# Reordering the end of the first graph layer: the fast-path decision, the source-column permutation and the last dense stores

A Trainium2 kernel in raw Bass, reviewed for correctness before it was run.

## The reference

~~~python
import numpy as np
import jax
import jax.numpy as jnp
def _softmax(x, axis=-1):
    return jax.nn.softmax(x, axis=axis)
def _gelu(x):
    return jax.nn.gelu(x, approximate=True)
def _silu(x):
    return jax.nn.silu(x)
def _sigmoid(x):
    return jax.nn.sigmoid(x)
def _layernorm(x, axis=-1, eps=1e-05):
    m = jnp.mean(x, axis=axis, keepdims=True)
    v = jnp.var(x, axis=axis, keepdims=True)
    return (x - m) / jnp.sqrt(v + eps)
def _scatter_add(tgt, idx, src, axis=0):
    return tgt.at[idx].add(src)
def _segment_sum(src, seg, n):
    return jax.ops.segment_sum(src, seg, n)
kernel_name = 'mk_gnn_preln_d2_gnn_r64_59b6d0'
def setup_inputs(seed: int=0):
    np.random.seed(seed)
    _w = jnp.asarray
    def _rec_inputs():
        import jax
        import jax.numpy as jnp
        _gk = jax.random.key(seed)
        x = -0.000202 + 1 * jax.random.normal(jax.random.fold_in(_gk, 1), (100000, 64), jnp.float32)
        src = jax.random.randint(jax.random.fold_in(_gk, 2), (50000,), 0, 100000, jnp.int32)
        dst = jax.random.randint(jax.random.fold_in(_gk, 3), (50000,), 0, 100000, jnp.int32)
        _o = jnp.argsort(dst, stable=True)
        src = src[_o]
        dst = dst[_o]
        edge_attr_32 = -5.16925e-05 + 1.00005 * jax.random.normal(jax.random.fold_in(_gk, 13), (50000, 32), jnp.float32)
        return (x, src, dst, edge_attr_32)
    x, src, dst, edge_attr_32 = _rec_inputs()
    def _L0_gnn_setup():
        import jax, jax.numpy as jnp
        import numpy as np
        N_NODES = 100000
        N_EDGES = 50000
        EDGE_OUT = 32
        HID = 128
        NODE_OUT = 64
        N_GRAPHS = 16
        key = jax.random.key(seed)
        ks = jax.random.split(key, 9)
        x = jax.random.normal(ks[0], (N_NODES, 64), dtype=jnp.float32)
        edge_index = jax.random.randint(ks[1], (2, N_EDGES), 0, N_NODES, dtype=jnp.int64)
        edge_attr = jax.random.normal(ks[2], (N_EDGES, EDGE_OUT), dtype=jnp.float32)
        u = jax.random.normal(ks[3], (N_GRAPHS, 1), dtype=jnp.float32)
        batch = jnp.sort(jax.random.randint(ks[4], (N_NODES,), 0, N_GRAPHS, dtype=jnp.int64))
        d_in = 3 * EDGE_OUT + 1
        W1 = jax.random.normal(ks[5], (d_in, HID), dtype=jnp.float32) / np.sqrt(d_in)
        b1 = jnp.zeros((HID,), dtype=jnp.float32)
        W2 = jax.random.normal(ks[6], (HID, NODE_OUT), dtype=jnp.float32) / np.sqrt(HID)
        b2 = jnp.zeros((NODE_OUT,), dtype=jnp.float32)
        return {'x': x, 'edge_index': edge_index, 'edge_attr': edge_attr, 'u': u, 'batch': batch, 'W1': W1, 'b1': b1, 'W2': W2, 'b2': b2}
    _L0_gnn_all = _L0_gnn_setup()
    _L0_gnn_in = {k: v for k, v in _L0_gnn_all.items() if k in ('u', 'W1', 'b1', 'W2', 'b2')}
    del _L0_gnn_all
    def _L1_gnn_setup():
        import jax, jax.numpy as jnp
        import numpy as np
        N_NODES = 100000
        key = jax.random.key(seed)
        k1, k2, k3, k4, k5 = jax.random.split(key, 5)
        feat = jax.random.normal(k1, (N_NODES, 64), dtype=jnp.float32)
        W = jax.random.normal(k2, (64, 64), dtype=jnp.float32) * 0.125
        b = jax.random.normal(k3, (64,), dtype=jnp.float32) * 0.01
        E = 25000
        src = jax.random.randint(k4, (E,), 0, N_NODES, dtype=jnp.int32)
        dst = jax.random.randint(k5, (E,), 0, N_NODES, dtype=jnp.int32)
        return {'feat': feat, 'W': W, 'b': b, 'src': src, 'dst': dst}
    _L1_gnn_all = _L1_gnn_setup()
    _L1_gnn_in = {k: v for k, v in _L1_gnn_all.items() if k in ('W', 'b')}
    del _L1_gnn_all
    return {'x': x, 'src': src, 'dst': dst, 'edge_attr_32': edge_attr_32, 'L0_gnn_u': _L0_gnn_in['u'], 'L0_gnn_W1': _L0_gnn_in['W1'], 'L0_gnn_b1': _L0_gnn_in['b1'], 'L0_gnn_W2': _L0_gnn_in['W2'], 'L0_gnn_b2': _L0_gnn_in['b2'], 'L1_gnn_W': _L1_gnn_in['W'], 'L1_gnn_b': _L1_gnn_in['b']}
def reference(x, src, dst, edge_attr_32, L0_gnn_u, L0_gnn_W1, L0_gnn_b1, L0_gnn_W2, L0_gnn_b2, L1_gnn_W, L1_gnn_b):
    import jax
    import jax.numpy as jnp
    def _L0_gnn_ref(x, edge_index, edge_attr, u, batch, W1, b1, W2, b2):
        import jax, jax.numpy as jnp
        import numpy as np
        N_NODES = 100000
        N_EDGES = 50000
        EDGE_OUT = 32
        HID = 128
        NODE_OUT = 64
        N_GRAPHS = 16
        N = x.shape[0]
        row = edge_index[0]
        seg_sum = jax.ops.segment_sum(edge_attr, row, num_segments=N)
        seg_max = jax.ops.segment_max(edge_attr, row, num_segments=N)
        cnt = jax.ops.segment_sum(jnp.ones((edge_attr.shape[0], 1), edge_attr.dtype), row, num_segments=N)
        seg_mean = seg_sum / jnp.maximum(cnt, 1.0)
        seg_max = jnp.where(cnt > 0, seg_max, 0.0)
        h = jnp.concatenate([seg_sum, seg_max, seg_mean, u[batch]], axis=1)
        h = jax.nn.relu(h @ W1 + b1)
        return h @ W2 + b2
    def _L1_gnn_ref(feat, W, b, src, dst):
        import jax, jax.numpy as jnp
        import numpy as np
        N_NODES = 100000
        agg = jax.ops.segment_sum(feat[src], dst, num_segments=feat.shape[0])
        h = agg @ W.T + b
        return jax.nn.relu(h)
    edge_index = jnp.stack([src, dst])
    batch0 = jnp.zeros((100000,), jnp.int32)
    h = jnp.maximum(_layernorm(x, axis=-1), 0.0)
    x = x + _L0_gnn_ref(h, edge_index, edge_attr_32, L0_gnn_u, batch0, L0_gnn_W1, L0_gnn_b1, L0_gnn_W2, L0_gnn_b2)
    h = jnp.maximum(_layernorm(x, axis=-1), 0.0)
    x = x + _L1_gnn_ref(h, L1_gnn_W, L1_gnn_b, src, dst)
    return x
_drawn_inputs = setup_inputs
def setup_inputs(seed=0):
    import zlib
    import numpy as np
    out = dict(_drawn_inputs(seed))
    spreads = {'L0_gnn_b1': (0.0, 0.1), 'L0_gnn_b2': (0.0, 0.1)}
    factors = {'L1_gnn_b': 8.0}
    for name, (base, spread) in spreads.items():
        noise = np.random.default_rng([zlib.crc32(name.encode()), seed]).standard_normal(out[name].shape)
        drawn = base * np.exp(spread * noise) if base else spread * noise
        out[name] = jnp.asarray(drawn.astype(out[name].dtype))
    for name, factor in factors.items():
        out[name] = (out[name] * factor).astype(out[name].dtype)
    return out
~~~

## The kernel before

This version passed the check below.

Parts that the change does not touch are left out, as marked.

~~~python
from contextlib import ExitStack
import concourse.bass as bass
from concourse import mybir
F32 = mybir.dt.float32
I32 = mybir.dt.int32
U32 = mybir.dt.uint32
U8 = mybir.dt.uint8
BF16 = mybir.dt.bfloat16
F16 = mybir.dt.float16
ALU = mybir.AluOpType
ACT = mybir.ActivationFunctionType
AX = mybir.AxisListType
P = 128
N = 100000
E = 50000
FE = 32
D = 64
HID = 128
EPS = 1e-5
COLS = 512
POS = P * COLS
BT = 4
BLK = BT * P
BLOCKS = -(-E // BLK)
PAIRS = BLOCKS // 2
STEP = 1024
UNIT = 128
PER = 8
WP = 112
CONST = (126, 127)
AHEAD = 1
REC = 66
KEY = 64
ROW = 4 * REC
GROUPS = 800
SPAN = 12
LAST = BLOCKS * PER
PAD = GROUPS * UNIT
DUMMY = STEP
ROWS = BLOCKS * STEP + DUMMY
HALF_E = E // 2
LOW = 15
SPLIT = 507 * P
LOW_TOP = SPLIT + 255
HIGH_ADD = 2 ** 16 + 256 - SPLIT
BIG = 3.4028e38
XRING = 8
HRING = 2
LEAD = 4
SP_LOADS = (6, 4)
RRING = 4
WRING = 4
ORING = 3
TAIL = 12
SRC_REC, SRC_WIN, SRC_HOT, SRC_EXP, SRC_ADD, SRC_PUT = 1, 3, 5, 6, 7, 9
DST_TAKE, DST_CONV, DST_REC, DST_WIN, DST_HOT, DST_EXP, DST_ADD, DST_PUT = 1, 2, 3, 6, 8, 9, 10, 12
KEY_AT, RSTD_AT = 416, 448
CHOICE = BLOCKS + 3
assert BLOCKS % 2 == 0 and N <= BLOCKS * STEP and PAD % STEP == 0
assert HALF_E < 2 ** LOW and LOW_TOP < 255 * 256 and PAD + HIGH_ADD < 2 ** 17
assert BT * REC <= DUMMY // P * D
assert HRING * STEP <= SPAN * GROUPS // 2
def valid(n):
    return 0 <= n < BLOCKS
def build(nc, x, src, dst, edge_attr, u, W1, b1, W2, b2, W, b, src_keys, dst_keys, src_cols, dst_cols, dst_lines, out):
    T = nc.dram_tensor("node_table", [ROWS, D], F32).ap()
    rows_src = nc.dram_tensor("rows_src", [3, POS], F32).ap()
    rows_dst = nc.dram_tensor("rows_dst", [1, POS], F32).ap()
    recs = [nc.dram_tensor(f"records{s}", [(BLOCKS + 1) * BLK, REC], F32).ap() for s in range(2)]
    with ExitStack() as ctx:
        def sb(name, shape, dt=F32):
            return ctx.enter_context(nc.sbuf_tensor(name, shape, dt))
        def ps(name, shape):
            return ctx.enter_context(nc.psum_tensor(name, shape, F32))
        def sem(name):
            return ctx.enter_context(nc.semaphore(name))
# ... lines 77 to 80 left out
        ident = sb("ident", [P, P])
        one = sb("one", [P, P])
        pos_i = sb("pos_i", [P, COLS], I32)
        pos_f = sb("pos_f", [P, COLS])
# ... lines 85 to 90 left out
        psign = sb("psign", [P, 1])
        eps_t = sb("eps_t", [P, 1])
        shifted = sb("shifted", [P, P + 2])
        node_of_i = sb("node_of_i", [P, STEP], I32)
# ... lines 95 to 133 left out
        row_f = sb("row_f", [1, P])
        rowmax = sb("rowmax", [P, 1])
        pmax = sb("pmax", [1, P + 1])
        carry_p = sb("carry_p", [P, 1])
        dn_f = sb("dn_f", [P, COLS])
        ds_f = sb("ds_f", [P, COLS])
        pair = sb("pair", [P, 2], I32)
        gi = [sb(f"gi{s}", [P, COLS], I32) for s in range(2)]
        share = sb("share", [P, COLS])
        sx = sb("sx", [P, COLS], I32)
        rn = [sb(f"rn{s}", [P, COLS]) for s in range(2)]
        low_node_i = sb("low_node_i", [P, 2], I32)
        low_node = sb("low_node", [P, 1])
        bound = sb("bound", [P, SPAN])
        bound_u = sb("bound_u", [P, SPAN])
        signs = sb("signs", [P, SPAN])
        less = sb("less", [P, SPAN + 1])
        in_group = sb("in_group", [P, SPAN], F16)
        shared = sb("shared", [P, SPAN * GROUPS], F16)
        above = shared[:, :].rearrange("p (k g) -> p k g", g=GROUPS)
        shared_f = shared[:, :].bitcast(F32)
        sign_out = sb("sign_out", [P, COLS])
        over = sb("over", [1, GROUPS])
        over2 = sb("over2", [1, GROUPS])
        start_row = [sb(f"start_row{s}", [1, GROUPS], I32) for s in range(2)]
        start_f = sb("start_f", [1, GROUPS])
        near_f = sb("near_f", [1, GROUPS])
        room = sb("room", [1, GROUPS])
        wrong = sb("wrong", [P, 6])
        wrong1 = sb("wrong1", [P, 1])
        fast = sb("fast", [1, 1], I32)
        xa = [sb(f"xa{b_}", [P, BT, D]) for b_ in range(XRING)]
        source_i = sb("source_i", [P, BT], I32)
        srow_a = sb("srow_a", [P, BT], I32)
        srow_b = sb("srow_b", [P, BT], I32)
        stage_i = sb("stage_i", [P, BT], I32)
        c_rows = [sb(f"c_rows{b_}", [96, 2 * BLK]) for b_ in range(2)]
        feats = [sb(f"feats{b_}", [96, BLK]) for b_ in range(2)]
        carry = sb("carry", [96, 1])
        hid = [sb(f"hid{b_}", [P, BLK]) for b_ in range(2)]
        dn_i, dcol_i = hid[0][:, :].bitcast(I32), hid[1][:, :].bitcast(I32)
        rec = [sb(f"rec{b_}", [P, BT, REC]) for b_ in range(RRING)]
        win = [sb(f"win{b_}", [P, 8, REC]) for b_ in range(WRING)]
        hot0 = [sb(f"oneh{b_}", [P, PER, UNIT]) for b_ in range(HRING)]
        hot1 = [shared_f[:, STEP * b_:STEP * (b_ + 1)].rearrange("p (s n) -> p s n", n=UNIT) for b_ in range(HRING)]
        hots = (hot0, hot1)
        din = [sb(f"din{b_}", [P, 2, BLK]) for b_ in range(2)]
        dout = [sb(f"dout{b_}", [P, 2, BLK]) for b_ in range(ORING)]
        stat = [sb(f"stat{b_}", [P, BT, 6]) for b_ in range(2)]
        mv = [sb(f"mv{b_}", [P, BT, 2]) for b_ in range(2)]
# ... lines 184 to 191 left out
        p_z = [ps(f"p_z{b_}", [P, BLK]) for b_ in range(2)]
        p_m = [ps(f"p_m{b_}", [P, BLK]) for b_ in range(2)]
        p_t = ps("p_t", [P, COLS])
        p_u = ps("p_u", [P, COLS])
        p_e = [[p_t, p_u], [p_t, p_u, p_z[1]]]
        p_d = [[p_m[0]], [p_m[0], p_z[0]]]
        p_s = [(p_t, p_u), p_m]
        s_w = sem("weights_loaded")
        s_const = sem("constants_made")
# ... lines 201 to 204 left out
        s_dplane = sem("dst_planes")
        s_dcols = sem("dst_columns")
        s_drows = sem("dst_source_rows")
        s_bound = sem("bounds_made")
        s_signs = sem("signs_summed")
# ... lines 210 to 216 left out
        s_base = sem("starts_summed")
        s_wrong = sem("wrong_counted")
        s_over = sem("groups_checked")
        s_wsum = sem("wrong_summed")
# ... lines 221 to 283 left out
        def tail_of(m):
            return tail_rows[m - (BLOCKS - TAIL)][:, :]
        def tail_block(table, m):
            return table[STEP * m:STEP * (m + 1), :].rearrange("(p s) d -> p (s d)", p=P)
        def rows_of(table, k):
            return table[STEP * 2 * k:STEP * (2 * k + 2), :].rearrange("(b p t) d -> p b (t d)", b=2, p=P)
        def looped_rows(table, m):
            return table[bass.ds(STEP * m, STEP), :].rearrange("(q p t) d -> p q (t d)", p=P, t=2)
        def buf_rows(tile, b_=0):
# ... lines 293 to 299 left out
        def _(sp):
# ... lines 301 to 314 left out
            sp.dma_start(dcol_i[:, :], dst_cols).then_inc(s_dstl, 16)
            sp.dma_start(gi[1][:, :], src_cols).then_inc(s_dcols, 16)
            sp.dma_start(pair[0:full - 1, :], as_rows(dst[COLS - 1:COLS - 1 + (full - 1) * COLS])[:, 0:2]).then_inc(s_dstl, 16)
            sp.dma_start(pair[full - 1:full, :], as_row(dst[full * COLS - 1:full * COLS + 1])).then_inc(s_dstl, 16)
# ... lines 319 to 328 left out
            store_row(1, hb, 3)
            sp.wait_ge(s_rw, 48)
            def windows(side, m):
                g = BLOCKS * side + m
                starts = start_row[side][0:1, PER * m:PER * m + SP_LOADS[side]]
                _, at = nc.values_load_multi_w_load_instructions(starts, engines=[mybir.EngineType.SP], min_val=0, max_val=E * ROW,
                                                                 skip_runtime_bounds_check_because="each start is a count of rows, lowered to its limit on the chip")
                for n in range(AHEAD + 1) if m == 0 else [min(m + AHEAD, BLOCKS - 1)]:
                    stored = BLOCKS * side + n
                    sp.wait_ge(rec_out[stored % RRING], 16 * (stored // RRING + 1))
                if side == 1 or m == BLOCKS - 1:
                    sp.wait_ge(expanded, g - WRING + 1)
                for q in range(SP_LOADS[side]):
                    sp.dma_start(win[g % WRING][0:WP, q, :].bitcast(U8), window_rows(side, at[q])).then_inc(win_in[g % WRING], 16)
            def load_dense(side, k, table):
                if k >= 2 or side == 1:
                    sp.wait_ge(added, BLOCKS * side + max(2 * k - 2, 0))
                sp.dma_start(din[k % 2][:, :, :], rows_of(table, k)).then_inc(d_in[side][k % 2], 16)
            def store_dense(side, k, table):
                sp.wait_ge(added, BLOCKS * side + 2 * k + 2)
                sp.dma_start(rows_of(table, k), dout[k % ORING][:, :, :]).then_inc(d_out[side][k % ORING], 16)
            for k in range(2):
                for r in range(3):
                    sp.dma_start(c_rows[k][FE * r:FE * (r + 1), :], rows_src[r, 2 * BLK * k:2 * BLK * (k + 1)].partition_broadcast(FE)).then_inc(rows_in[k], 16)
            for n in range(BLOCKS + SRC_PUT + 2):
                if n == SRC_WIN:
                    sp.wait_ge(s_preset, WRING)
                    sp.wait_ge(s_tail, 64)
                    sp.wait_ge(s_start, 1)
                if (n - SRC_HOT) % 2 == 0 and valid(n - SRC_HOT):
                    load_dense(0, (n - SRC_HOT) // 2, x)
                if valid(n - SRC_WIN):
                    windows(0, n - SRC_WIN)
                if (n - SRC_PUT) % 2 == 0 and valid(n - SRC_PUT):
                    store_dense(0, (n - SRC_PUT) // 2, T)
            for b_ in range(ORING):
                sp.wait_ge(d_out[0][b_], 16 * ((PAIRS - 1 - b_) // ORING + 1))
            sp.sem_inc(table_ok, 1)
            sp.wait_ge(s_fast, 1)
            with sp.If(sp.value_load(fast[0:1, 0:1], min_val=0, max_val=1)):
                for m in range(BLOCKS - TAIL, BLOCKS):
                    sp.dma_start(tail_of(m), tail_block(T, m)).then_inc(tail_in, 16)
                def store_tail(m):
                    sp.wait_ge(added, BLOCKS + m + 1)
                    sp.dma_start(tail_block(out, m), tail_of(m)).then_inc(tail_out, 16)
                for n in range(BLOCKS + DST_PUT + 2):
                    if valid(n - DST_WIN):
                        windows(1, n - DST_WIN)
                    if (n - DST_HOT) % 2 == 0 and valid(n - DST_HOT) and (n - DST_HOT) // 2 < ringed[1]:
                        load_dense(1, (n - DST_HOT) // 2, T)
                    if (n - DST_PUT) % 2 == 0 and valid(n - DST_PUT) and (n - DST_PUT) // 2 < ringed[1]:
                        store_dense(1, (n - DST_PUT) // 2, out)
                    if BLOCKS - TAIL <= n - DST_PUT - 1 < BLOCKS:
                        store_tail(n - DST_PUT - 1)
                for b_ in range(ORING):
                    sp.wait_ge(d_out[1][b_], 16 * ((ringed[1] - 1 - b_) // ORING + 1))
                sp.wait_ge(tail_out, 16 * TAIL)
            with sp.Else():
                def dense(side, table, to):
                    def step(n):
                        sp.dma_start(buf_rows(din[0]), looped_rows(table, n)).then_inc(g_dense_in[side], 16)
                        sp.wait_ge(g_dense_ok[side], n + 1)
                        sp.dma_start(looped_rows(to, n), buf_rows(dout[0])).then_inc(g_dense_out[side], 16)
                        sp.wait_ge(g_dense_out[side], 16 * (n + 1))
                        sp.sem_inc(sp_steps, 1)
# ... lines 394 to 419 left out
        def _(pool):
# ... lines 421 to 462 left out
            def gather_attr(n):
                for t in range(BT):
                    if t == 0 and n >= XRING:
                        pool.wait_ge(turned, n - XRING + 1)
                    g.indirect_dma_start(
                        out=xa[n % XRING][:, t, 0:FE], out_offset=None, in_=edge_attr,
                        in_offset=bass.IndirectOffsetOnAxis(ap=gi[0][:, BT * n + t:BT * n + t + 1], axis=0)).then_inc(gathered[n % XRING], 16)
            def gather_x(n):
                k = BLOCKS + n
# ... lines 472 to 474 left out
                for t in range(BT):
# ... lines 476 to 481 left out
                    elif t == 3 and valid(behind - DST_ADD):
                        pool.wait_ge(added, BLOCKS + behind - DST_ADD + 1)
                    g.indirect_dma_start(
                        out=xa[k % XRING][:, t, :], out_offset=None, in_=T,
                        in_offset=bass.IndirectOffsetOnAxis(ap=gi[1][:, BT * n + t:BT * n + t + 1], axis=0)).then_inc(gathered[k % XRING], 16)
            pool.wait_ge(s_gi, 1)
            for n in range(BLOCKS):
# ... lines 489 to 497 left out
            for side, (row, more) in enumerate(((start_f, over), (near_f, over2))):
# ... lines 499 to 508 left out
                if side == 0:
                    link(last)
            last.then_inc(s_over, 1)
            pool.wait_ge(s_fast, 1)
            with pool.If(pool.value_load(fast[0:1, 0:1], min_val=0, max_val=1)):
                pool.wait_ge(s_drows, 1)
                pool.wait_ge(table_ok, 1)
                for n in range(BLOCKS):
                    gather_x(n)
            with pool.Else():
                def scatter(side, table):
                    with g.Fori(0, BLOCKS) as n:
                        pool.wait_ge(g_row_ok[side], n + 1)
# ... lines 522 to 543 left out
        def _(act):
# ... lines 545 to 619 left out
            act.wait_ge(s_pt[0], 15)
            from_columns(gi[0], p_t).then_inc(s_gi, 1)
            act.wait_ge(s_bound, 2)
            count_below(nodef)
# ... lines 624 to 629 left out
            for n in range(BLOCKS + SRC_WIN):
                if valid(n - 1):
                    hidden(n - 1)
                if n % 2 == 0 and n >= 2 and valid(n + 2):
                    load_rows((n + 2) // 2)
                if n == 3:
                    act.wait_ge(s_base, 2)
                    for h, row in enumerate(p_s[0]):
                        last = s.copy(start_f[:, 400 * h:400 * (h + 1)], row[0:1, 0:400])
                    last.then_inc(s_near, 1)
                if valid(n - SRC_REC):
                    record(0, n - SRC_REC)
                    store_rec(0, n - SRC_REC)
                if n == SRC_WIN:
                    act.wait_ge(s_tail, 64)
                    act.wait_ge(s_start, 1)
                if valid(n - SRC_WIN):
                    upper_windows(0, n - SRC_WIN)
            def deviation(n):
                act.wait_ge(var_ok, n + 1)
                s.activation(sd[n % 2][:, :], mv[n % 2][:, :, 1], ACT.Sqrt, bias=eps_t[:, :]).then_inc(sd_ok, 1)
            def take_turned(n):
                act.wait_ge(ht_ok, n + 1)
                s.activation(agg[n % 2][:, :], p_g[n % 2][:, 0:2 * P], ACT.Relu).then_inc(hts_ok, 1)
            act.wait_ge(s_fast, 1)
            with act.If(act.value_load(fast[0:1, 0:1], min_val=0, max_val=1)):
                for n in range(BLOCKS + DST_WIN):
                    if valid(n):
                        deviation(n)
                    if valid(n - DST_TAKE):
                        take_turned(n - DST_TAKE)
                    if valid(n - DST_REC):
                        record(1, n - DST_REC)
                        store_rec(1, n - DST_REC)
                    if valid(n - DST_WIN):
                        upper_windows(1, n - DST_WIN)
            with act.Else():
                with s.Fori(0, BLOCKS) as n:
                    act.wait_ge(g_var, n + 1)
                    s.activation(sd[0][:, :], mv[0][:, :, 1], ACT.Sqrt, bias=eps_t[:, :]).then_inc(g_sd, 1)
                    act.wait_ge(g_norm, n + 1)
                    for t in range(BT):
                        last = s.activation(hn[0][:, t, :], xa[0][:, t, :], ACT.Relu,
# ... lines 673 to 675 left out
        def _(dve):
# ... lines 677 to 704 left out
            def positions():
                v.tensor_copy(pos_f[:, :], pos_i[:, :])
                link(v.tensor_scalar(srcs_i[:, :], pos_i[:, :], DUMMY - 1, None, ALU.bitwise_and))
                link(v.tensor_scalar(dummy_f[:, :], srcs_i[:, :], float(BLOCKS * STEP), None, ALU.add))
                link(v.tensor_scalar(next_pos[:, :], pos_f[:, :], 1.0, None, ALU.add))
            def constant_rows():
                link(v.tensor_scalar(part_f[:, :], c_bc[:, :], ident[:, CONST[0]:CONST[0] + 1], None, ALU.mult))
                link(v.scalar_tensor_tensor(added_rows[:, :], b_bc[:, :], ident[:, CONST[1]:CONST[1] + 1], part_f[:, :], ALU.mult, ALU.add))
                v.tensor_copy(rowmax[:, :], eps_t[:, :]).then_inc(s_wts, 1)
            def bounds(first_node_i):
                link(v.tensor_scalar(low_node_i[:, 0:1], first_node_i, 7, None, ALU.logical_shift_right))
                link(v.tensor_copy(low_node[:, :], low_node_i[:, 0:1]))
                link(v.tensor_scalar(bound_u[:, :], span_f[:, :], low_node[:, 0:1], None, ALU.add))
                v.tensor_scalar(bound[:, :], bound_u[:, :], float(UNIT), UNIT / 2 - 0.5, ALU.mult, ALU.add).then_inc(s_bound, 1)
            def rows_above():
                for k in range(SPAN):
                    v.tensor_scalar(above[:, k, :], group_of[:, :], bound_u[:, k:k + 1], None, ALU.is_gt)
                dve.wait_ge(s_signs, SPAN * 2)
                link(v.tensor_scalar(less[:, 1:SPAN + 1], signs[:, :], 0.5, COLS / 2, ALU.mult, ALU.add))
                v.tensor_tensor(in_group[:, :], less[:, 1:SPAN + 1], less[:, 0:SPAN], ALU.subtract).then_inc(s_above, 1)
            def group_starts():
                dve.wait_ge(s_near, 2)
                v.scalar_tensor_tensor(start_row[0][:, :], start_f[:, :], float(ROW), limit[:, :], ALU.mult, ALU.min).then_inc(s_start, 1)
            def choice():
                dve.wait_ge(s_over, 1)
                v.reduce_sum(wrong[0:1, 0:1], over[:, 0:LAST], AX.X)
                v.reduce_sum(wrong[0:1, 1:2], over2[:, 0:LAST], AX.X)
                v.tensor_scalar(wrong[0:1, 4:5], start_f[:, LAST:LAST + 1], float(E), None, ALU.not_equal)
                link(v.tensor_scalar(wrong[0:1, 5:6], near_f[:, LAST:LAST + 1], float(E), None, ALU.not_equal))
                v.reduce_sum(wrong1[:, :], wrong[:, :], AX.X).then_inc(s_wrong, 1)
                dve.wait_ge(s_wsum, 1)
                v.tensor_scalar(fast[:, :], p_m[1][0:1, 0:1], 0.0, None, ALU.is_equal).then_inc(s_fast, 1)
            def beside_turn(t):
                if t == 0:
                    dve.wait_ge(s_const, 1)
                    dve.wait_ge(s_dstl, 64)
                    bounds(dn_i[:, 0:1])
                elif t == 1:
                    dve.wait_ge(s_dcast, 1)
                    link(v.tensor_tensor(ends[:, 1:COLS], dn_f[:, 1:COLS], dn_f[:, 0:COLS - 1], ALU.is_lt))
                elif t == 3:
                    link(v.reduce_sum(wrong[:, 2:3], ends[:, 1:COLS], AX.X))
                elif t == 6:
                    full = E // COLS
                    v.tensor_tensor(wrong[0:full, 3:4], pair[0:full, 1:2], pair[0:full, 0:1], ALU.is_lt)
                elif t == 4:
                    halves_first()
# ... lines 752 to 757 left out
                elif t == 11:
                    positions()
            def permute(tile, up, down):
                v.tensor_scalar(tm[:, :].bitcast(I32), tile[:, :], 2 ** down - 1, up, ALU.bitwise_and, ALU.logical_shift_left)
                link(v.tensor_scalar(td[:, :].bitcast(I32), tile[:, :], down, 2 ** up - 1, ALU.logical_shift_right, ALU.bitwise_and))
                link(v.scalar_tensor_tensor(tile[:, :], tile[:, :], -1024, tm[:, :].bitcast(I32), ALU.bitwise_and, ALU.bitwise_or))
                link(v.tensor_tensor(tile[:, :], tile[:, :], td[:, :].bitcast(I32), ALU.bitwise_or))
            def encode():
                v.tensor_scalar(td[:, :], node_i[:, :], 2.0, float(HIGH_ADD - LOW_TOP), ALU.mult, ALU.add)
                link(v.tensor_scalar(ka[:, :], node_i[:, :], -1.0, float(LOW_TOP), ALU.mult, ALU.add))
                link(v.scalar_tensor_tensor(tm[:, :], node_i[:, :], float(SPLIT), td[:, :], ALU.is_ge, ALU.mult))
                link(v.tensor_tensor(kb[:, :].bitcast(I32), ka[:, :], tm[:, :], ALU.add))
                link(v.scalar_tensor_tensor(ka[:, :].bitcast(I32), kb[:, :].bitcast(I32), LOW, low_i[:, :], ALU.logical_shift_left, ALU.bitwise_or))
# ... lines 771 to 850 left out
            def decode(side):
                link(v.tensor_scalar(srcs_i[:, :], sorted_in[:, :].bitcast(I32), 2 ** LOW - 1, None, ALU.bitwise_and))
                link(v.scalar_tensor_tensor(gidx_f[:, :], half_a[:, :], float(HALF_E), srcs_i[:, :], ALU.mult, ALU.add))
                v.tensor_scalar(gidx_f[:, :], gidx_f[:, :], float(E - 1), None, ALU.min).then_inc(s_tt[side], 1)
                link(v.tensor_scalar(node_i[:, :].bitcast(U32), sorted_in[:, :].bitcast(U32), LOW, None, ALU.logical_shift_right))
                v.tensor_scalar(nodef[:, :], node_i[:, :], -1.0, float(LOW_TOP), ALU.mult, ALU.add)
# ... lines 857 to 861 left out
                if side == 1:
                    dve.wait_ge(s_pt[side], 15)
                    to_columns(gi[side], p_t).then_inc(s_gi, 1)
            def prepare(side, ka, kb):
                dve.wait_ge(s_pt[side], 16)
# ... lines 867 to 870 left out
                if side == 0:
                    link(v.scalar_tensor_tensor(kb[:, :], tm[:, :], 0.5, pos_f[:, :], ALU.is_lt, ALU.mult))
                    v.reduce_max(rowmax[:, :], kb[:, :], AX.X).then_inc(s_tt[side], 1)
                    v.memset(pmax[:, 0:1], 0.0)
                    link(v.tensor_scalar(td[:, :], tm[:, :], 2.0, -1.0, ALU.mult, ALU.add))
# ... lines 876 to 900 left out
            encode()
            v.tensor_copy(rowmax[:, :], psign[:, :]).then_inc(s_keys, 1)
            sort(s_tt[0], s_pt[0], beside_turn)
            decode(0)
# ... lines 905 to 930 left out
            def onehots(side, m):
                k = BLOCKS * side + m
                if side == 1 and m < HRING:
                    dve.wait_ge(s_preset1, HRING)
                elif side == 1:
                    dve.wait_ge(expanded, k - HRING + 1)
                dve.wait_ge(keys_up, k + 1)
                v.scalar_tensor_tensor(hots[side][m % HRING][0:WP, :, :],
                                       key_at(k).unsqueeze(2).to_broadcast([WP, PER, UNIT]), -float(STEP * m),
                                       node_of[0:WP, :].rearrange("p (s n) -> p s n", n=UNIT), ALU.add, ALU.is_equal).then_inc(hot_ok, 1)
            def add_dense(side, m):
                k, pair_, b_ = BLOCKS * side + m, m // 2, m % 2
                dve.wait_ge(expanded, k + 1)
                if pair_ >= ringed[side]:
                    if m == 2 * ringed[side]:
                        dve.wait_ge(tail_in, 16 * TAIL)
                    v.scalar_tensor_tensor(tail_of(m), p_e[side][m % len(p_e[side])][:, :], 0.0, tail_of(m),
                                           ALU.max, ALU.add).then_inc(added, 1)
                    return
                if b_ == 0:
                    dve.wait_ge(d_in[side][pair_ % 2], 16 * (pair_ // 2 + 1))
                    if pair_ >= ORING:
                        dve.wait_ge(d_out[side][pair_ % ORING], 16 * (pair_ // ORING))
                to = p_e[side][m % len(p_e[side])]
                if side == 0:
                    ins = v.tensor_tensor(dout[pair_ % ORING][:, b_, :], to[:, :], din[pair_ % 2][:, b_, :], ALU.add)
                else:
                    ins = v.scalar_tensor_tensor(dout[pair_ % ORING][:, b_, :], to[:, :], 0.0, din[pair_ % 2][:, b_, :], ALU.max, ALU.add)
                ins.then_inc(added, 1)
            def less_constant(n):
                dve.wait_ge(m_ok, n + 1)
# ... lines 962 to 966 left out
            scale_attr(1)
            for n in range(BLOCKS + SRC_ADD):
                if valid(n):
                    scans(n)
                if valid(n - SRC_ADD):
                    add_dense(0, n - SRC_ADD)
                if valid(n - SRC_HOT):
                    keys_to_psum(0, n - SRC_HOT)
                if valid(n + 2):
                    scale_attr(n + 2)
                if valid(n - SRC_HOT):
                    onehots(0, n - SRC_HOT)
                if valid(n - SRC_REC):
                    less_constant(n - SRC_REC)
                if n == 1:
                    rows_above()
                if n == 3:
                    group_starts()
                if n == BLOCKS + 1:
                    dve.wait_ge(s_dcols, 16)
                    permute(gi[1], 3, 7)
                    v.tensor_copy(rowmax[:, :], eps_t[:, :]).then_inc(s_drows, 1)
                if n == CHOICE:
                    choice()
            dve.wait_ge(table_ok, 1)
            dve.wait_ge(s_fast, 1)
            links = step[0]
            with dve.If(dve.value_load(fast[0:1, 0:1], min_val=0, max_val=1)):
                def moments(n):
                    k = BLOCKS + n
                    dve.wait_ge(gathered[k % XRING], 16 * BT * (k // XRING + 1))
                    for t in range(BT):
                        last = v.bn_stats(stat[n % 2][:, t, :], xa[k % XRING][:, t, :])
                    last.then_inc(stat_ok, 1)
                    dve.wait_ge(stat_ok, n + 1)
                    for t in range(BT):
                        last = v.bn_aggr(mv[n % 2][:, t, :], stat[n % 2][:, t, :])
                    last.then_inc(var_ok, 1)
                def normalize(n):
                    dve.wait_ge(sd_ok, n + 1)
                    up = p_m[1][:, RSTD_AT + BT * (n % 2):RSTD_AT + BT * (n % 2 + 1)]
                    v.reciprocal(up, sd[n % 2][:, :]).then_inc(rstd_ok, 1)
                    dve.wait_ge(rstd_ok, n + 1)
# ... lines 1010 to 1024 left out
            with dve.Else():
                step[0] = links
                dve.wait_ge(s_col, 2)
                def dense(side, row):
                    def step(n):
                        dve.wait_ge(g_dense_in[side], 16 * (n + 1))
                        v.tensor_tensor(dout[0][:, 0, :].rearrange("p (q d) -> p q d", d=D),
                                        din[0][:, 0, :].rearrange("p (q d) -> p q d", d=D),
                                        row[:, :].unsqueeze(1).to_broadcast([P, 2 * BT, D]), ALU.add).then_inc(g_dense_ok[side], 1)
                        dve.wait_ge(g_dense_out[side], 16 * (n + 1))
                        v.tensor_copy(rowmax[:, :], eps_t[:, :])
                    with v.Fori(0, BLOCKS - 1) as n:
                        step(n)
                    step(BLOCKS - 1)
                def stage_rows(side):
                    with v.Fori(0, BLOCKS) as n:
# ... lines 1041 to 1043 left out
                        dve.wait_ge(g_sent[side], 16 * BT * (n + 1))
                        v.tensor_copy(rowmax[:, :], eps_t[:, :])
                permute(sx, 3, 7)
                dense(0, c_bc)
                stage_rows(0)
                v.tensor_copy(carry_p[:, :], eps_t[:, :]).then_inc(g_pad, 1)
                halves_first()
                dve.wait_ge(g_dst_in, 16)
# ... lines 1052 to 1059 left out
                with v.Fori(0, BLOCKS) as n:
                    v.tensor_copy(stage_i[:, :], gi[1][:, bass.ds(BT * n, BT)]).then_inc(g_edge, 1)
                    dve.wait_ge(g_source, 16 * BT * (n + 1))
                    v.tensor_scalar(srow_a[:, :], source_i[:, :], 127, 3, ALU.bitwise_and, ALU.logical_shift_left)
# ... lines 1064 to 1098 left out
        def _(pe):
# ... lines 1100 to 1132 left out
            def index_turns(side):
                pe.wait_ge(s_tt[side], 15)
                turn_columns(p_t, gidx_f).then_inc(s_pt[side], 1)
                pe.wait_ge(s_tt[side], 16)
                mm(p_u[:, 258:259], shifted[:, 0:P], side_out[:, 0:1], start=True, stop=True)
                mm(p_u[:, 259:260], shifted[:, 2:P + 2], side_out[:, 1:2], start=True, stop=True).then_inc(s_pt[side], 1)
            sort_turns(s_tt[0], s_pt[0], between_turns)
            index_turns(0)
            pe.wait_ge(s_tt[0], 17)
            tr(p_u[0:1, 0:P], rowmax[:, :], ident[:, :]).then_inc(s_pt[0], 1)
            pe.wait_ge(s_tt[0], 18)
            mm(p_u[:, 256:257], pmax[0:1, 0:P], one[0:1, 0:1], start=True, stop=True).then_inc(s_pt[0], 1)
            pe.wait_ge(s_tt[0], 19)
            turn_columns(p_u, ha).then_inc(s_pt[0], 1)
# ... lines 1147 to 1158 left out
            def layer1(n):
                pe.wait_ge(feats_ok, n + 1)
                mm(p_z[n % 2][:, :], w1_s[:, :], feats[n % 2][:, :], start=True, stop=True).then_inc(z_ok, 1)
            def layer2(n):
                pe.wait_ge(hid_ok, n + 1)
                if n >= 1:
                    pe.wait_ge(copied, n)
                for t in range(BT):
                    last = mm(p_m[0][:, D * t:D * (t + 1)], hid[n % 2][:, P * t:P * (t + 1)], w2_s[:, :], start=True, stop=True)
                last.then_inc(m_ok, 1)
            def expand(side, m):
# ... lines 1170 to 1172 left out
                if side == 1 or m >= 2:
                    pe.wait_ge(added, max(k - len(ring) + 1, BLOCKS * side))
                stream(to, BLK)
                pe.wait_ge(hot_ok, k + 1)
                for s in range(PER):
                    last = mm(to[:, D * s:D * (s + 1)], hots[side][m % HRING][:, s, :], win[k % WRING][:, s, 0:D], start=True, stop=True)
                last.then_inc(expanded, 1)
            def stream(bank, width):
                mm(bank[:, 0:width], one[:, :], one[:, :].unsqueeze(1).to_broadcast([P, width // P, P]), start=True, stop=True)
            turn_attr(0)
            for n in range(BLOCKS + SRC_EXP):
                if valid(n + 1):
                    turn_attr(n + 1)
                if n == 2:
                    sum_starts(0, 2)
                if valid(n - SRC_EXP):
                    expand(0, n - SRC_EXP)
                if valid(n - 1):
                    layer2(n - 1)
                if n == CHOICE:
                    pe.wait_ge(s_wrong, 1)
                    mm(p_m[1][0:1, 0:1], wrong1[:, 0:1], one[:, 0:1], start=True, stop=True).then_inc(s_wsum, 1)
                if valid(n):
                    layer1(n)
            pe.wait_ge(s_fast, 1)
            with pe.If(pe.value_load(fast[0:1, 0:1], min_val=0, max_val=1)):
                def turn_h(n):
                    pe.wait_ge(h_ok, n + 1)
                    for h in range(2):
                        last = tr(p_g[n % 2][:, P * h:P * (h + 1)], hn[n % 2][:, 2 * h:2 * h + 2, :].rearrange("p t d -> p (t d)"), ident[:, :])
                    last.then_inc(ht_ok, 1)
                def conv(n):
                    k = BLOCKS + n
                    pe.wait_ge(hts_ok, n + 1)
                    pe.wait_ge(copied, max(k - 1, BLOCKS))
                    for h in range(2):
                        last = mm(p_d[1][n % 2][:, P * h:P * (h + 1)], agg[n % 2][:, P * h:P * (h + 1)], wd[:, :, :].rearrange("p t d -> p (t d)"),
                                  start=True, stop=True)
                    last.then_inc(m_ok, 1)
                for n in range(BLOCKS + DST_EXP):
                    if valid(n - DST_EXP):
                        expand(1, n - DST_EXP)
                    if valid(n - DST_EXP) and valid(n - DST_EXP + 1):
                        pe.wait_ge(added, max(BLOCKS + n - DST_EXP + 1 - len(p_e[1]) + 1, BLOCKS))
                        stream(p_e[1][(n - DST_EXP + 1) % len(p_e[1])], BLK // 2)
                    if valid(n - DST_CONV):
# ... lines 1219 to 1221 left out
            with pe.Else():
# ... lines 1223 to 1227 left out
                with nc.tensor.Fori(0, BLOCKS) as n:
# ... lines 1229 to 1234 left out
                    for t in range(BT):
                        last = mm(p_m[0][:, D * t:D * (t + 1)], gagg[0:D + 1, t::BT], wb_s[:, :], start=True, stop=True)
                    last.then_inc(g_y, 1)
_INS = ['x', 'src', 'dst', 'edge_attr_32', 'L0_gnn_u', 'L0_gnn_W1', 'L0_gnn_b1', 'L0_gnn_W2', 'L0_gnn_b2',
        'L1_gnn_W', 'L1_gnn_b']
def kernel(**inputs):
# ... lines 1241 to 1263 left out
    for name, a in laid.items():
        arrays[f"in_{name}_dram"] = a
        args.append(nc.dram_tensor(f"in_{name}_dram", a.shape, _mybir.dt.from_np(a.dtype), kind="ExternalInput").ap())
    args.append(nc.dram_tensor("out_dram", (ROWS, D), _mybir.dt.float32, kind="ExternalOutput").ap())
# ... lines 1268 to 1272 left out
~~~

## The change

The change shortens the tail of the first pass by taking work that is not urgent out of the pipelined loops. The two overflow sums move to the Scalar engine through an accumulator output, the two end-count comparisons move into `group_starts`, and the decision and the `gi[1]` permutation run after the Vector loop. The last pair of table blocks is stored block by block, so the first half leaves before the second is added. Sync waits for `s_drows` before it fills the tail tiles, because the permutation now ends later.

~~~diff
--- before.py
+++ after.py
@@ -54,9 +54,8 @@
 TAIL = 12
 SRC_REC, SRC_WIN, SRC_HOT, SRC_EXP, SRC_ADD, SRC_PUT = 1, 3, 5, 6, 7, 9
 DST_TAKE, DST_CONV, DST_REC, DST_WIN, DST_HOT, DST_EXP, DST_ADD, DST_PUT = 1, 2, 3, 6, 8, 9, 10, 12
 KEY_AT, RSTD_AT = 416, 448
-CHOICE = BLOCKS + 3
 assert BLOCKS % 2 == 0 and N <= BLOCKS * STEP and PAD % STEP == 0
 assert HALF_E < 2 ** LOW and LOW_TOP < 255 * 256 and PAD + HIGH_ADD < 2 ** 17
 assert BT * REC <= DUMMY // P * D
 assert HRING * STEP <= SPAN * GROUPS // 2
@@ -158,8 +157,9 @@
         start_row = [sb(f"start_row{s}", [1, GROUPS], I32) for s in range(2)]
         start_f = sb("start_f", [1, GROUPS])
         near_f = sb("near_f", [1, GROUPS])
         room = sb("room", [1, GROUPS])
+        room2 = sb("room2", [1, LAST])
         wrong = sb("wrong", [P, 6])
         wrong1 = sb("wrong1", [P, 1])
         fast = sb("fast", [1, 1], I32)
         xa = [sb(f"xa{b_}", [P, BT, D]) for b_ in range(XRING)]
@@ -343,8 +343,11 @@
             def load_dense(side, k, table):
                 if k >= 2 or side == 1:
                     sp.wait_ge(added, BLOCKS * side + max(2 * k - 2, 0))
                 sp.dma_start(din[k % 2][:, :, :], rows_of(table, k)).then_inc(d_in[side][k % 2], 16)
+            def store_block(m, table):
+                sp.wait_ge(added, m + 1)
+                sp.dma_start(rows_of(table, m // 2)[:, m % 2, :], dout[m // 2 % ORING][:, m % 2, :]).then_inc(d_out[0][m // 2 % ORING], 16)
             def store_dense(side, k, table):
                 sp.wait_ge(added, BLOCKS * side + 2 * k + 2)
                 sp.dma_start(rows_of(table, k), dout[k % ORING][:, :, :]).then_inc(d_out[side][k % ORING], 16)
             for k in range(2):
@@ -358,15 +361,18 @@
                 if (n - SRC_HOT) % 2 == 0 and valid(n - SRC_HOT):
                     load_dense(0, (n - SRC_HOT) // 2, x)
                 if valid(n - SRC_WIN):
                     windows(0, n - SRC_WIN)
-                if (n - SRC_PUT) % 2 == 0 and valid(n - SRC_PUT):
+                if (n - SRC_PUT) % 2 == 0 and valid(n - SRC_PUT) and n - SRC_PUT < BLOCKS - 2:
                     store_dense(0, (n - SRC_PUT) // 2, T)
+            for m in (BLOCKS - 2, BLOCKS - 1):
+                store_block(m, T)
             for b_ in range(ORING):
-                sp.wait_ge(d_out[0][b_], 16 * ((PAIRS - 1 - b_) // ORING + 1))
+                sp.wait_ge(d_out[0][b_], 16 * ((PAIRS - 1 - b_) // ORING + 1 + (b_ == (PAIRS - 1) % ORING)))
             sp.sem_inc(table_ok, 1)
             sp.wait_ge(s_fast, 1)
             with sp.If(sp.value_load(fast[0:1, 0:1], min_val=0, max_val=1)):
+                sp.wait_ge(s_drows, 1)
                 for m in range(BLOCKS - TAIL, BLOCKS):
                     sp.dma_start(tail_of(m), tail_block(T, m)).then_inc(tail_in, 16)
                 def store_tail(m):
                     sp.wait_ge(added, BLOCKS + m + 1)
@@ -650,8 +656,12 @@
                 s.activation(sd[n % 2][:, :], mv[n % 2][:, :, 1], ACT.Sqrt, bias=eps_t[:, :]).then_inc(sd_ok, 1)
             def take_turned(n):
                 act.wait_ge(ht_ok, n + 1)
                 s.activation(agg[n % 2][:, :], p_g[n % 2][:, 0:2 * P], ACT.Relu).then_inc(hts_ok, 1)
+            act.wait_ge(s_over, 1)
+            s.activation(room2[:, :], over[:, 0:LAST], ACT.Copy, accum_out=wrong[0:1, 0:1]).then_inc(s_over, 1)
+            act.wait_ge(s_over, 2)
+            s.activation(room2[:, :], over2[:, 0:LAST], ACT.Copy, accum_out=wrong[0:1, 1:2]).then_inc(s_over, 1)
             act.wait_ge(s_fast, 1)
             with act.If(act.value_load(fast[0:1, 0:1], min_val=0, max_val=1)):
                 for n in range(BLOCKS + DST_WIN):
                     if valid(n):
@@ -724,14 +734,12 @@
                 v.tensor_tensor(in_group[:, :], less[:, 1:SPAN + 1], less[:, 0:SPAN], ALU.subtract).then_inc(s_above, 1)
             def group_starts():
                 dve.wait_ge(s_near, 2)
                 v.scalar_tensor_tensor(start_row[0][:, :], start_f[:, :], float(ROW), limit[:, :], ALU.mult, ALU.min).then_inc(s_start, 1)
+                v.tensor_scalar(wrong[0:1, 4:5], start_f[:, LAST:LAST + 1], float(E), None, ALU.not_equal)
+                v.tensor_scalar(wrong[0:1, 5:6], near_f[:, LAST:LAST + 1], float(E), None, ALU.not_equal)
             def choice():
-                dve.wait_ge(s_over, 1)
-                v.reduce_sum(wrong[0:1, 0:1], over[:, 0:LAST], AX.X)
-                v.reduce_sum(wrong[0:1, 1:2], over2[:, 0:LAST], AX.X)
-                v.tensor_scalar(wrong[0:1, 4:5], start_f[:, LAST:LAST + 1], float(E), None, ALU.not_equal)
-                link(v.tensor_scalar(wrong[0:1, 5:6], near_f[:, LAST:LAST + 1], float(E), None, ALU.not_equal))
+                dve.wait_ge(s_over, 3)
                 v.reduce_sum(wrong1[:, :], wrong[:, :], AX.X).then_inc(s_wrong, 1)
                 dve.wait_ge(s_wsum, 1)
                 v.tensor_scalar(fast[:, :], p_m[1][0:1, 0:1], 0.0, None, ALU.is_equal).then_inc(s_fast, 1)
             def beside_turn(t):
@@ -981,14 +989,12 @@
                 if n == 1:
                     rows_above()
                 if n == 3:
                     group_starts()
-                if n == BLOCKS + 1:
-                    dve.wait_ge(s_dcols, 16)
-                    permute(gi[1], 3, 7)
-                    v.tensor_copy(rowmax[:, :], eps_t[:, :]).then_inc(s_drows, 1)
-                if n == CHOICE:
-                    choice()
+            choice()
+            dve.wait_ge(s_dcols, 16)
+            permute(gi[1], 3, 7)
+            v.tensor_copy(rowmax[:, :], eps_t[:, :]).then_inc(s_drows, 1)
             dve.wait_ge(table_ok, 1)
             dve.wait_ge(s_fast, 1)
             links = step[0]
             with dve.If(dve.value_load(fast[0:1, 0:1], min_val=0, max_val=1)):
@@ -1188,13 +1194,12 @@
                 if valid(n - SRC_EXP):
                     expand(0, n - SRC_EXP)
                 if valid(n - 1):
                     layer2(n - 1)
-                if n == CHOICE:
-                    pe.wait_ge(s_wrong, 1)
-                    mm(p_m[1][0:1, 0:1], wrong1[:, 0:1], one[:, 0:1], start=True, stop=True).then_inc(s_wsum, 1)
                 if valid(n):
                     layer1(n)
+            pe.wait_ge(s_wrong, 1)
+            mm(p_m[1][0:1, 0:1], wrong1[:, 0:1], one[:, 0:1], start=True, stop=True).then_inc(s_wsum, 1)
             pe.wait_ge(s_fast, 1)
             with pe.If(pe.value_load(fast[0:1, 0:1], min_val=0, max_val=1)):
                 def turn_h(n):
                     pe.wait_ge(h_ok, n + 1)
~~~

## The check

The check is the build for the chip, then a run in the instruction-level simulator with its race detector on. The run must end, and the outputs must be finite and agree with the reference within bounds. The ways it can end:

A. it passes
B. a data race: two accesses to the same memory (SBUF, PSUM or DRAM) that nothing orders, a PSUM bank conflict among them
C. a semaphore race: a wait that different increments can meet, or an increment or clear that is not ordered with a wait and can change what the wait sees
D. deadlock or hang: instructions wait on each other for ever, whether the build finds the cycle, the simulator stops, or the run times out
E. NaN or inf turns up in an output or on the way
F. wrong values: finite, but they differ from the reference by more than the check allows
G. a read of memory that was never written or still holds another tile's data, or an access out of bounds
H. the build refuses the kernel: no space, an operand or instruction that the hardware rules do not allow, or a check of the builder such as low-precision accumulation
I. the chip stops the program with an error

## The review, before the run

**`s_over`.** Pool increments it once, with `last.then_inc(s_over, 1)`. Scalar waits for 1, increments to 2, waits for 2 and increments to 3; Vector waits for 3. Scalar's increments follow its own first wait, so only Pool can satisfy that wait, and the value 3 needs all three increments. Side 0 of Pool's check is linked before side 1, so the value 1 covers both `over` and `over2`. The wait for 2 also orders the two writes to `room2`.

**`wrong`.** Scalar writes columns 0 and 1 on partition 0, and Vector reads them after `dve.wait_ge(s_over, 3)`. Columns 2 to 5 are other bytes. Columns 4 and 5 are now written at n = 3 without a link. The final `reduce_sum` is still ordered after them. Later `onehots` increments `hot_ok`, PE waits for it and increments `expanded`, and Vector waits for that in `add_dense`. The old code likewise let one link cover earlier Vector instructions. The initial fill of `wrong` is not shown. It must precede the `beside_turn` writes, and Scalar is far downstream of those.

**`start_f`, `near_f`.** `group_starts` waits for `s_near` 2. The second increment follows the `start_f` copy on Scalar. The `near_f` copy is not shown; the count suggests it gives the first increment.

**Last stores.** BLOCKS = 98, PAIRS = 49, and pair 48 uses `dout[0]`. The loop skips n − 9 = 96, and `store_block` handles 96 and 97 after `added` reaches 97 and 98. `d_out[0][0]` receives 16 full stores plus 2 halves, which is 18 × 16. The wait is 16 · (17 + 1). Slots 1 and 2 receive 16 stores each and wait for 16 × 16. Vector's reuse wait for pair 48 is 16 · 16, met before either half is issued. The transfer of block 96 reads `[:, 0, :]` while Vector writes `[:, 1, :]`, so the bytes are disjoint. Both sides have shape [128, 512].

**Permutation.** `permute` uses `tm` and `td`, which the tail tiles may share. It now runs after `s_fast`, so `s_fast` and `table_ok` no longer cover it. `sp.wait_ge(s_drows, 1)` precedes every tail load. Pool already waits for `s_drows` before `gather_x`. In the fast branch, Scalar and PE wait for Vector products made after the permutation. The last `permute` instruction is linked before the `rowmax` copy that signals.

**PSUM.** The one-element matmul into `p_m[1]` shares a bank with the keys. PE waits for `s_wrong`, which follows all of Vector's key work and Scalar's loop. Vector reads the result only after `s_wsum`. The PSUM skill page's rule on bank and quadrant is therefore kept.

**Deadlock.** Scalar's loop, Pool's 98 gathers and PE's `expand(0, 97)` need nothing from `choice`. PE's last expand needs `hot_ok` 98 and `added` 96, both given before Vector leaves its loop. Sync issues the `s_dcols` load early. `table_ok` needs only `added` 98 and the stores. No cycle appears.

**Operands and numerics.** `room2` is [1, 784], matching `over[:, 0:LAST]`, with LAST = 784 below GROUPS = 800. Data are fp32, and the sum replaces `reduce_sum` over the same range. `signs` and `sign_out` suggest the accumulator form is already in use here. If the sum were wrongly nonzero, the slow branch would be taken instead.

**Space.** `room2` adds 3136 bytes per partition. The tensors shown total about 137 KB, and those left out perhaps 50 to 60 KB, against about 208 KiB usable. This probably fits but cannot be closed from the lines shown.

The least trust goes to the permutation running beside the start of the fast branch, since the tail aliases are not shown; SBUF space comes next.

Chances: A 0.86, B 0.05, C 0.02, D 0.02, E 0.005, F 0.01, G 0.01, H 0.02, I 0.005.

Forecast: A

## The result

The version passed the check. It also gave the right result on a Trainium2 chip.

## An earlier try

An earlier version of this change failed with a data race:

~~~text
RaceCondition: Single-core race (core 0)
WRITE(tm) without proper synchronization with prior op READ(tm) which is DVE instruction #1148, but this WRITE is only synchronized with DVE instructions through #1145. The current op is SDMA packets on HWDGE queue of SP (qSPDynamicHW) engines 0,1,2,3,4,5,6,7,8,9,10,11,12,13,14,15 (#722 on engine 0).
Prior Instruction I-13402 : DVE TensorScalarPtr wait:S[vector_step]>=214 out=[dt.int32@gi1_set:[[512, 128], [1, 512]]] in=[dt.int32@gi1_set:[[512, 128], [1, 512]], -1024, dt.int32@tm_set:[[512, 128], [1, 512]]] op0=AluOpType.bitwise_and reverse0=False op1=AluOpType.bitwise_or reverse1=False apply_transpose=False is_tensor_scalar_addr=False is_scalar_tensor_tensor=True is_tensor_tensor_scan=False negate_second_output=False  update:S[vector_step]++1
Current Instruction I-2269 :  SP DMACopy out=[dt.float32@tm_set:[[512, 128], [1, 512]]] in=[dt.float32@node_table_set+5898240:[[512, 128], [1, 512]]] queue=qSPDynamicHW mode=Copy oob_is_err=True cce_op=AluOpType.bypass single_packet=False ant_dge_precooked=True  update:S[tail_rows_in]+=16
~~~

From that version to this one:

~~~diff
--- before.py
+++ after.py
@@ -365,18 +365,19 @@
                 if (n - SRC_PUT) % 2 == 0 and valid(n - SRC_PUT) and n - SRC_PUT < BLOCKS - 2:
                     store_dense(0, (n - SRC_PUT) // 2, T)
             for m in (BLOCKS - 2, BLOCKS - 1):
                 store_block(m, T)
             for b_ in range(ORING):
                 sp.wait_ge(d_out[0][b_], 16 * ((PAIRS - 1 - b_) // ORING + 1 + (b_ == (PAIRS - 1) % ORING)))
             sp.sem_inc(table_ok, 1)
             sp.wait_ge(s_fast, 1)
             with sp.If(sp.value_load(fast[0:1, 0:1], min_val=0, max_val=1)):
+                sp.wait_ge(s_drows, 1)
                 for m in range(BLOCKS - TAIL, BLOCKS):
                     sp.dma_start(tail_of(m), tail_block(T, m)).then_inc(tail_in, 16)
                 def store_tail(m):
                     sp.wait_ge(added, BLOCKS + m + 1)
                     sp.dma_start(tail_block(out, m), tail_of(m)).then_inc(tail_out, 16)
                 for n in range(BLOCKS + DST_PUT + 2):
                     if valid(n - DST_WIN):
                         windows(1, n - DST_WIN)
                     if (n - DST_HOT) % 2 == 0 and valid(n - DST_HOT) and (n - DST_HOT) // 2 < ringed[1]:
~~~

## Which parts matter

Each of these was run through the same check:

- the change without its part at lines 369 to 654 (from `for m in range(BLOCKS - TAIL, BLOCKS):`) of the kernel before: deadlocked ("DeadlockException: Deadlock detected! / simulate(): machine quiescent with 16 timeline(s) still parked — deadlock: /   core 0 I-13391: parked on SemWait { wait: SyncWait { sync_type: semaphore, id: 120, ant_name: Some("groups_checked"), wait_mode: sem_ge_imm, wait_value: Some(3), wait_reg: None }, receive_overhead_ns: 7 }")

## Why

**The permutation against the tail loads.** This is the place that decides the result. In the kernel before, `permute(gi[1], 3, 7)` ran at `n == BLOCKS + 1` and `choice()` at `n == CHOICE`, which is BLOCKS + 3. Anything that waited for `s_fast` therefore came after the permutation.

In the new order `choice()` stands first. It increments `s_fast`, and only then does Vector permute. `permute` uses `tm` and `td` as scratch.

The earlier try shows that a tail tile shares the memory of `tm`. Its race report names a Sync DMA that writes `tm` from `node_table_set+5898240`. A block holds STEP · D = 1024 · 64 = 65536 elements, and 5898240 / 65536 = 90. The load is therefore that of block 90, whose tile is `tail_rows[4]`, since BLOCKS − TAIL = 86.

The report puts the earlier access at a Vector instruction with -1024, `bitwise_and` and `bitwise_or`, which is the third line of `permute`. Vector's order was known only through #1145, while that read is #1148. This fits a decision that ends at #1145, with the `tm` write, the `td` write and the `tm` read after it.

The only difference between the two versions is `sp.wait_ge(s_drows, 1)`. The increment sits on the `rowmax` copy behind the linked instructions of `permute`, so the reads of `tm` and `td` are complete before any tail load starts. Pool needs no new line, because it already waits for `s_drows` before `gather_x` reads `gi[1]`.

**The count of `s_over`.** Pool increments it once after both sides of its check. Scalar waits for 1, increments, waits for 2 and increments. Vector waits for 3. In Scalar's stream the two activations stand before `act.wait_ge(s_fast, 1)`. In Vector's stream the wait for 3 stands before the increment of `s_fast`.

The run without the part at lines 369 to 654 deadlocked with a wait parked on `groups_checked` at 3. That is Vector's wait in `choice()`. By its range, the part left out holds Scalar's activations and Sync's new wait. Without the activations, `s_over` stops at 1. Vector then never reaches the increment of `s_fast`, and the engines that wait for `s_fast` stay behind it. This run shows that the increments are needed; it stopped before it could say anything about the `s_drows` wait. Moving the activations behind Scalar's `s_fast` wait should leave Vector parked at the same wait (not run).

**The split store.** With BLOCKS = 98 there are 49 pairs, and the last, pair 48, uses slot 0. Slot 0 gets 16 whole stores and two halves, 18 · 16 in all. The term `(b_ == (PAIRS - 1) % ORING)` raises its wait from 17 · 16 to 18 · 16. Without the term, `table_ok` could rise while one store is in flight, and Pool's gathers from `T` would no longer be ordered after it (not run).

**The flags in `wrong`.** Columns 4 and 5 are written at n = 3 without a link. Later Vector work increments `hot_ok`, PE answers with `expanded`, and Vector waits for that long before the final sum.

**Not settled.** No run shown establishes that the accumulator sums are right when a group overflows. A wrong nonzero sum would only select the slow branch, and a wrong zero would not show on inputs that fit. The slow branch after this change is not shown to have run. The fill of `wrong`, the body of `link` and the full SBUF sum are in lines left out, though the build accepted the kernel.

## On a chip

The version also gave the right result on a Trainium2 chip, so for these inputs a simulator pass left nothing visibly open. The VectorE page of the Trainium skill says that a read after a write on that engine can return stale data when no semaphore stands between two consecutive ops; here the `hot_ok` and `expanded` chain in the code stands between the unlinked flag writes and the final sum. Nothing shown covers other inputs or the slow branch on the chip.

## The review in hindsight

The forecast was right. The deciding step was in the paragraph on the permutation: "It now runs after `s_fast`, so `s_fast` and `table_ok` no longer cover it", followed by "`sp.wait_ge(s_drows, 1)` precedes every tail load". The review only supposed that the tail tiles share `tm` and `td`, and it closed the case anyway. The earlier try shows the sharing of `tm` and the race that this one line removes.

The count for `s_over` was also right: "the value 3 needs all three increments" is what the run with a part left out shows, as a deadlock at that wait. The count of 18 · 16 for the split store agrees with the code.

The review gave its least trust to the permutation running beside the start of the fast branch, which is where the earlier try failed. It also noted that a wrongly nonzero sum would choose the slow branch. It did not draw the further point that a pass says little about the sums themselves.

## What to carry to other kernels

When work is moved behind a signal that used to follow it, list every buffer that work reads or writes, scratch included, and check each engine that waits for the signal and then uses the same memory, under the same or another name. Here one missing wait on one engine was a data race, although the gathers already had theirs. When a semaphore's target is raised, find each increment in its stream and check that none stands behind a wait which the raised target must first release.
